# Transformer layer: grouped self-attention with rotary embedding, cross-attention, quantised linear

A Trainium2 kernel in raw Bass, and a series of changes to it. Each change is traced through the code, then its result is given.

The kernel runs self-attention over eight rows, then cross-attention over eight key heads by eight rows, then a linear layer, with the activations kept in on-chip memory. Each engine has its own program: the sync engine loads and stores, the tensor engine multiplies and transposes into PSUM, the scalar engine takes exponentials and high parts, the vector engine takes maxima, copies and low parts, and gpsimd does helper arithmetic on SBUF. `split_matmuls` forms a precise product from high and low parts with three matmuls per chunk. In self-attention `steps` walks the rows, and within a row the tensor engine interleaves the scores, transposes and values of eight key heads with the next row's projections and the previous row's output. Ordering between engines comes from counted semaphores, whose awaited counts are mostly computed from the row and head numbers.

## The inputs

The reference program's inputs, by name, type and shape:

~~~text
x: float32 [8, 128, 512]
ctx_4096: float32 [8, 128, 512]
L0_attn_Wq: float32 [512, 512]
L0_attn_Wk: float32 [128, 512]
L0_attn_Wv: float32 [128, 512]
L0_attn_Wo: float32 [512, 512]
L0_xattn_Wq: float32 [512, 4096]
L0_xattn_Wk: float32 [512, 1024]
L0_xattn_Wv: float32 [512, 1024]
L0_xattn_Wo: float32 [4096, 512]
L0_xattn_q_norm_w: float32 [128]
L0_xattn_k_norm_w: float32 [128]
L0_ffn_weight_q4: int32 [8192, 16]
L0_ffn_weight_scale: float32 [8192, 1]
L0_ffn_bias: float32 [512]
~~~

## The kernel

This version passes the check below. Parts that the changes do not touch are left out, as marked.

~~~python
from contextlib import ExitStack
import concourse.bass as bass
from concourse import mybir
ALU = mybir.AluOpType
ACT = mybir.ActivationFunctionType
AX = mybir.AxisListType
F32 = mybir.dt.float32
F32R = mybir.dt.float32r
BF16 = mybir.dt.bfloat16
I32 = mybir.dt.int32
P = 128
B, S, D = 8, 128, 512
C = D // P
H, KVH, HD = 32, 8, 16
G = H // KVH
HALF = HD // 2
XKVH, XG, XD = 8, 4, 128
KV = 2 * S
LN_EPS, RMS_EPS = 1e-5, 1e-6
NEG = -3.3895313892515355e38
WARM_UP = 24
def wait(eng, sem, count):
    if not (isinstance(count, int) and count <= 0):
        eng.wait_ge(sem, count)
def wait_apart(eng, sem, count, started):
    if not isinstance(count, int):
        count = eng.snap(count)
    eng.wait_ge(started, 1)
    wait(eng, sem, count)
def f32(ap):
    return ap.bitcast(F32)
def steps(eng, count, body):
    body(0)
    with eng.Fori(1, count - 2) as step:
        body(step)
    body(count - 2)
    body(count - 1)
def exists(row):
    return not isinstance(row, int) or 0 <= row < B
def split_matmuls(pe, out, parts, start=True, stop=True):
    terms = [(a, b) for lh, ll, rh, rl in parts for a, b in ((lh, rh), (lh, rl), (ll, rh))]
    for i, (lhsT, rhs) in enumerate(terms):
        mm = pe.matmul(out, lhsT, rhs, start=start and i == 0, stop=stop and i == len(terms) - 1)
    return mm
def self_attention(nc, mem, io):
    with ExitStack() as ctx:
        def sb(name, shape, dt=F32):
            return ctx.enter_context(nc.sbuf_tensor(name, shape, dt))
        def ps(name, shape=(P, 512)):
            return ctx.enter_context(nc.psum_tensor(name, list(shape), F32))
        def signals(names):
            return [ctx.enter_context(nc.semaphore(name)) for name in names.split()]
# ... lines 53 to 65 left out
        rstd2 = sb("a_rstd2", [P, 1])
        xn = sb("a_xn", [P, D])
        xnT = [sb(f"a_xnT_{x}", [P, C, S], F32R) for x in ("hi", "lo")]
        xn2 = sb("a_xn2", [P, D])
        rot_c = sb("rot_c", [P, H + KVH, HD])
        rot_s = sb("rot_s", [P, H + KVH, HD])
        rot = sb("rot", [P, H + KVH, HD])
        q_stack = sb("q_stack", [P, H, 4, HD], F32R)
        k_stack = sb("k_stack", [P, KVH, 4, 2, HD], F32R)
        qT = sb("a_qT", [P, H // 2, S], F32R)
        kT = sb("a_kT", [P, KVH, 2, S], F32R)
        v_sb = sb("a_v", [P, KVH, HD])
        v_pad = sb("a_v_pad", [P, KVH, KVH * HD + HD])
        neg_max = sb("a_neg_max", [P, 2, G])
        total = sb("a_total", [P, H])
        inv = sb("a_inv", [P, H])
        p = sb("a_p", [P, 2, G, S])
        pT = sb("a_pT", [P, 2, G, S])
        inv_wide = sb("a_inv_wide", [P, G, KVH, HD])
        invT = sb("a_invT", [P, G, S])
        o = sb("a_o", [P, G, S])
        oT = [sb(f"a_oT_{x}", [P, G, S], F32R) for x in ("hi", "lo")]
        acc, xT, cT, ident, minus_half = mem["x"], mem["xT"], mem["cT"], mem["ident"], mem["minus_half"]
        ps_s = [mem["ps_kv"], mem["ps_q"]]
        ps_pT = [ps(f"a_ps_pT{i}") for i in range(2)]
        ps_o = ps("a_ps_o")
        ps_t = ps("a_ps_t")
        ps_u = ps("a_ps_u")
        ps_w = ps("a_ps_w")
        x0_in, x_in, wkv_in, tab_in, wo_in, ctx_in, *wq_in = signals("x0_in x_in awkv_in tab_in awo_in ctx_in awq0_in awq1_in")
        (xnT_ps, q_ps, kv_ps, qT_ps, kT_ps, s_ps, pT_ps, pv_ps, invT_ps, y_ps, x2T_ps) = signals(
            "xnT_ps q_ps kv_ps qT_ps kT_ps s_ps pT_ps pv_ps invT_ps y_ps x2T_ps")
        exp_done, xn_hi, q_hi, qT_sb, invT_sb, o_hi, x2_hi = signals("exp_done xn_hi q_hi qT_sb invT_sb o_hi x2_hi")
# ... lines 99 to 108 left out
        def _(sp):
            sp.dma_start(acc[:, 0:2, :], io["x"][0:2].rearrange("b s d -> s b d")).then_inc(x0_in, 16)
            for c in (0, 2):
                sp.dma_start(raw_qo[:, c:c + 2, :], io["a_wq"][:, c:c + 2, :]).then_inc(wq_in[c // 2], 16)
            sp.dma_start(raw_kv[:], io["a_wkv"]).then_inc(wkv_in, 16)
            sp.dma_start(cos[:], io["cos"]).then_inc(tab_in, 16)
            sp.dma_start(sin[:], io["sin"]).then_inc(tab_in, 16)
            sp.dma_start(acc[:, 2:B, :], io["x"][2:B].rearrange("b s d -> s b d")).then_inc(x_in, 16)
            sp.wait_ge(w_lo, 2)
            sp.dma_start(raw_qo[:], io["a_wo"]).then_inc(wo_in, 16)
            def step(n):
                wait(sp, ctx_lo, n)
                sp.dma_start(ctx_raw[:], io["ctxT"][bass.ds(n, 1)].rearrange("o p w -> p (o w)")).then_inc(ctx_in, 16)
                if isinstance(n, int) and n == B - 2:
                    sp.dma_start(norm_w[:, 0:1], io["q_norm"]).then_inc(norm_in, 16)
                    sp.dma_start(norm_w[:, 1:2], io["k_norm"]).then_inc(norm_in, 16)
                    sp.wait_ge(wo_lo, 1)
                    sp.wait_ge(wkv_lo, 1)
                    sp.dma_start(raw_kv[:].rearrange("p c n -> p (c n)"), io["x_wkv"][0]).then_inc(xw_in, 16)
                    sp.dma_start(raw_qo[:].rearrange("p c n -> p (c n)"), io["x_wq"][0]).then_inc(xw_in, 16)
            steps(sp, B, step)
        @block.gpsimd
        def _(pool):
# ... lines 132 to 146 left out
            pool.wait_ge(wkv_hi, 1)
            pool.tensor_tensor(wkv[1][:], raw_kv[:], f32(wkv[0][:]), ALU.subtract).then_inc(wkv_lo, 1)
            pool.memset(kT[:].bitcast(F32), 0.0).then_inc(zeroed, 1)
            pool.memset(v_pad[:], 0.0).then_inc(zeroed, 1)
            def rotate_queries(m):
                pool.wait_ge(roped, 2 * m + 1)
                wait(pool, q_lo, m)
                pool.tensor_tensor(rot[:, 0:H, :], rot_c[:, 0:H, :], rot_s[:, 0:H, :], ALU.add).then_inc(rot_ok, 1)
            def rotate_keys(m):
                pool.wait_ge(roped, 2 * m + 2)
                wait(pool, kT_ps, 2 * m)
                pool.tensor_tensor(rot[:, H:, :], rot_c[:, H:, :], rot_s[:, H:, :], ALU.add).then_inc(rot_ok, 1)
                c, s, keys = (t[:, H:, :].unsqueeze(2).broadcast_to([P, KVH, 4, HD]) for t in (rot_c, rot_s, rot))
# ... lines 160 to 164 left out
            def rstd_2(n):
                wait_apart(pool, moments2_ok, n + 1, zeroed)
                pool.tensor_scalar(rstd2[:], moments2[:, 1:2], LN_EPS, None, ALU.add).then_inc(var2_eps, 1)
                wait_apart(pool, var2_eps, n + 1, zeroed)
                pool.tensor_tensor(rstd2[:], rstd2[:], minus_half[:, 0:1], ALU.pow).then_inc(rstd2_ok, 1)
# ... lines 170 to 198 left out
        def _(act):
            def xn_high(m):
                act.wait_ge(xnT_ps, m + 1)
                act.activation(xnT[0][:], ps_t[:], ACT.Copy).then_inc(xn_hi, 1)
            def queries_high(m):
                act.wait_ge(rot_ok, 2 * m + 1)
                wait(act, qT_ps, 4 * m)
                act.activation(q_stack[:, :, 0:2, :], rot[:, 0:H, :].unsqueeze(2).broadcast_to([P, H, 2, HD]),
                               ACT.Copy).then_inc(q_hi, 1)
            def query_tiles(m, i):
                act.wait_ge(qT_ps, 4 * m + i + 1)
                act.activation(qT[:, 4 * i:4 * i + 4, :], (ps_t if i % 2 else ps_u)[:], ACT.Copy).then_inc(qT_sb, 1)
            def exps(n, j):
                act.wait_ge(max_ok, KVH * n + j + 1)
                if j == 0:
                    wait(act, inv_ok, n)
                for g in range(G):
                    e = act.activation(p[:, j % 2, g, :], ps_s[j % 2][:, g * S:(g + 1) * S], ACT.Exp,
                                       bias=neg_max[:, j % 2, g:g + 1], accum_out=total[:, G * j + g:G * j + g + 1])
                e.then_inc(exp_done, 1)
            def inverse_transposed(n):
                act.wait_ge(invT_ps, n + 1)
                act.activation(invT[:], ps_u[:], ACT.Copy).then_inc(invT_sb, 1)
            def output_high(n):
                act.wait_ge(o_ok, n + 1)
                act.activation(oT[0][:], o[:], ACT.Copy).then_inc(o_hi, 1)
            def x2_high(n):
                act.wait_ge(x2T_ps, n + 1)
                act.activation(xT[0][:, :, bass.ds(n * S, S)], ps_t[:].rearrange("p (c s) -> p c s", c=C),
                               ACT.Copy).then_inc(x2_hi, 1)
            xn_high(0)
            act.wait_ge(wkv_in, 16)
            act.activation(wkv[0][:], raw_kv[:], ACT.Copy).then_inc(wkv_hi, 1)
            xn_high(1)
            queries_high(0)
# ... lines 234 to 262 left out
        def _(dve):
            def normalised(m):
                dve.wait_ge(rstd_ok, 1 if isinstance(m, int) and m < 2 else 2)
                wait(dve, xnT_ps, m)
                row = acc[:, bass.ds(m, 1), :].rearrange("p o d -> p (o d)")
                dve.tensor_scalar(xn[:], row, moments[:, bass.ds(m, 1), 0], rstd[:, bass.ds(m, 1)],
                                  ALU.subtract, ALU.mult).then_inc(xn_ok, 1)
            def xn_low(m):
                dve.wait_ge(xn_hi, m + 1)
                dve.tensor_tensor(xnT[1][:], ps_t[:].rearrange("p (c s) -> p c s", c=C), f32(xnT[0][:]),
                                  ALU.subtract).then_inc(xn_lo, 1)
# ... lines 274 to 276 left out
                def table(t, a, b):
                    return t[:, which, a:b].unsqueeze(1).broadcast_to([P, hi - lo, b - a])
# ... lines 279 to 282 left out
            def rope_queries(m):
                wait(dve, rot_ok, 2 * m - 1)
                rope(m, ps_u[:], q_ps, 0, H, 0)
            def rope_keys(m):
                wait(dve, k_hi, m)
                rope(m, ps_w[:, 0:KVH * HD], kv_ps, H, H + KVH, 1)
                wait(dve, v_padded, m)
                dve.tensor_copy(v_sb[:], ps_w[:, KVH * HD:2 * KVH * HD].rearrange("p (h d) -> p h d", d=HD)).then_inc(v_ok, 1)
            def queries_low(m):
                dve.wait_ge(q_hi, m + 1)
                dve.tensor_tensor(q_stack[:, :, 2:4, :], rot[:, 0:H, :].unsqueeze(2).broadcast_to([P, H, 2, HD]),
                                  f32(q_stack[:, :, 0:2, :]), ALU.subtract).then_inc(q_lo, 1)
            def key_tiles(m, i):
                dve.wait_ge(kT_ps, 2 * m + i + 1)
                for r in range(2):
                    rows = slice(64 * r, 64 * r + 64)
                    c = dve.tensor_copy(kT[rows, 4 * i:4 * i + 4, r, :],
                                        ps_w[rows, :].rearrange("p (h s) -> p h s", s=S))
                c.then_inc(kT_sb, 1)
            def pad_values(m):
                dve.wait_ge(v_ok, m + 1)
                wait(dve, pv_ps, KVH * m)
                dve.tensor_copy(v_pad[:, :, 0:HD], v_sb[:]).then_inc(v_padded, 1)
            def maxima(n, j):
                dve.wait_ge(s_ps, KVH * n + j + 1)
                dve.tensor_reduce(neg_max[:, j % 2, :], ps_s[j % 2][:].rearrange("p (g s) -> p g s", g=G),
                                  AX.X, ALU.max, negate=True).then_inc(max_ok, 1)
            def probs_transposed(n, j):
                dve.wait_ge(pT_ps, KVH * n + j + 1)
                dve.tensor_copy(pT[:, j % 2], ps_pT[j % 2][:].rearrange("p (g s) -> p g s", g=G)).then_inc(pT_sb, 1)
            def inverse_totals(n):
                dve.wait_ge(exp_done, KVH * (n + 1))
                dve.reciprocal(inv[:], total[:]).then_inc(inv_ok, 1)
                dve.wait_ge(inv_ok, n + 1)
                wait(dve, invT_ps, n)
                dve.tensor_copy(inv_wide[:], inv[:].rearrange("p (j g) -> p g j", g=G).unsqueeze(3)
                                .broadcast_to([P, G, KVH, HD])).then_inc(wide_ok, 1)
            def output(n):
                dve.wait_ge(invT_sb, n + 1)
                dve.wait_ge(pv_ps, KVH * (n + 1))
                dve.tensor_tensor(o[:], ps_o[:].rearrange("p (g s) -> p g s", g=G), invT[:], ALU.mult).then_inc(o_ok, 1)
            def output_low(n):
                dve.wait_ge(o_hi, n + 1)
                dve.tensor_tensor(oT[1][:], o[:], f32(oT[0][:]), ALU.subtract).then_inc(o_lo, 1)
            def residual(n):
                dve.wait_ge(y_ps, n + 1)
                row = acc[:, bass.ds(n, 1), :].rearrange("p o d -> p (o d)")
                dve.tensor_tensor(row, ps_w[:], row, ALU.add).then_inc(acc_ok, 1)
            def statistics_2(n):
                row = acc[:, bass.ds(n, 1), :].rearrange("p o d -> p (o d)")
                wait_apart(dve, acc_ok, n + 1, stats_ok)
                dve.bn_stats(stats2[:], row).then_inc(stats2_ok, 1)
                wait_apart(dve, stats2_ok, n + 1, stats_ok)
                dve.bn_aggr(moments2[:], stats2[:]).then_inc(moments2_ok, 1)
            def normalised_2(n):
                dve.wait_ge(rstd2_ok, n + 1)
                dve.tensor_scalar(xn2[:], acc[:, bass.ds(n, 1), :].rearrange("p o d -> p (o d)"), moments2[:, 0:1], rstd2[:, 0:1],
                                  ALU.subtract, ALU.mult).then_inc(xn2_ok, 1)
            def x2_low(n):
                dve.wait_ge(x2_hi, n + 1)
                dve.tensor_tensor(xT[1][:, :, bass.ds(n * S, S)], ps_t[:].rearrange("p (c s) -> p c s", c=C),
                                  f32(xT[0][:, :, bass.ds(n * S, S)]), ALU.subtract).then_inc(x2_lo, 1)
            dve.wait_ge(x0_in, 16)
            for b in range(2):
# ... lines 347 to 353 left out
            for c in range(2):
                half = slice(2 * c, 2 * c + 2)
                dve.wait_ge(wq_in[c], 16)
                dve.tensor_copy(wq[0][:, half, :], raw_qo[:, half, :]).then_inc(w_hi, 1)
                if c == 0:
                    xn_low(0)
                dve.wait_ge(w_hi, c + 1)
                dve.tensor_tensor(wq[1][:, half, :], raw_qo[:, half, :], f32(wq[0][:, half, :]), ALU.subtract).then_inc(w_lo, 1)
            normalised(1)
            dve.wait_ge(tab_in, 32)
# ... lines 364 to 367 left out
            dve.wait_ge(x_in, 16)
            def statistics(rows):
                for b in rows:
                    dve.bn_stats(stats[:, b, :], acc[:, b, :]).then_inc(stats_ok, 1)
# ... lines 372 to 381 left out
            def step(n):
                for j in range(KVH):
# ... lines 384 to 419 left out
                    if j in (1, 2) and isinstance(n, int) and n == B - 1:
                        dve.wait_ge(xw_in, 32)
                        dve.wait_ge(kv_ps, B)
                        w, raw = ((wkv, raw_kv), (wq, raw_qo))[j - 1]
                        dve.tensor_copy(w[0][:], raw[:]).then_inc(xw_hi, 1)
# ... lines 425 to 436 left out
        def _(pe):
            def xn_transposed(m):
                pe.wait_ge(xn_ok, m + 1)
                wait(pe, xn_lo, m)
                wait(pe, qT_sb, 4 * m - 4)
                for c in range(C):
                    mm = pe.transpose(ps_t[:, c * S:(c + 1) * S], xn[:, c * P:(c + 1) * P], ident[:])
                mm.then_inc(xnT_ps, 1)
            def project_queries(m):
                pe.wait_ge(xn_hi, m + 1)
                pe.wait_ge(xn_lo, m + 1)
                wait(pe, qT_sb, 4 * m - 1)
                wait(pe, invT_sb, m - 1)
                split_matmuls(pe, ps_u[:], [(xnT[0][:, c, :], xnT[1][:, c, :], wq[0][:, c, :], wq[1][:, c, :])
                                            for c in range(C)]).then_inc(q_ps, 1)
            def project_keys_values(m):
                wait(pe, kT_sb, 2 * m)
                split_matmuls(pe, ps_w[:, 0:2 * KVH * HD],
                              [(xnT[0][:, c, :], xnT[1][:, c, :], wkv[0][:, c, :], wkv[1][:, c, :])
                               for c in range(C)]).then_inc(kv_ps, 1)
            def query_tiles(m, i):
                if i == 0:
                    pe.wait_ge(roped, 2 * m + 1)
                    pe.wait_ge(q_lo, m + 1)
                if i == 1:
                    wait(pe, qT_sb, 4 * m)
                    if exists(m + 1):
                        pe.wait_ge(xn_lo, m + 2)
                if i == 2:
                    pe.wait_ge(qT_sb, 4 * m + 1)
                if i == 3:
                    pe.wait_ge(qT_sb, 4 * m + 2)
                    wait(pe, x2_lo, m - 1)
                tile = ps_t if i % 2 else ps_u
                for h in range(4):
# ... lines 472 to 474 left out
            def key_tiles(m, i):
                if i == 0:
                    pe.wait_ge(k_lo, m + 1)
                    pe.wait_ge(v_ok, m + 1)
                    wait(pe, acc_ok, m - 1)
                else:
                    pe.wait_ge(kT_sb, 2 * m + 1)
# ... lines 482 to 485 left out
            def scores(n, j):
                pe.wait_ge(qT_sb, 4 * n + j // 2 + 1)
                pe.wait_ge(kT_sb, 2 * n + j // 4 + 1)
                wait(pe, exp_done, KVH * n + j - 1)
                tile = ps_s[j % 2]
                pe.matmul(tile[:], ident16[:], mask[:].rearrange("p g s -> p (g s)"), start=True, stop=False)
                for h in range(2):
                    mm = pe.matmul(tile[:, 2 * h * S:(2 * h + 2) * S], qT[:, 2 * j + h, :],
                                   kT[:, j].rearrange("p r s -> p (r s)"), start=False, stop=h == 1)
                mm.then_inc(s_ps, 1)
            def probs_transposed(n, j):
                pe.wait_ge(exp_done, KVH * n + j + 1)
                wait(pe, pT_sb, KVH * n + j - 1)
                for g in range(G):
                    mm = pe.transpose(ps_pT[j % 2][:, g * S:(g + 1) * S], p[:, j % 2, g, :], ident[:])
                mm.then_inc(pT_ps, 1)
            def values(n, j):
                pe.wait_ge(pT_sb, KVH * n + j + 1)
                if j == 0:
                    pe.wait_ge(v_padded, n + 1)
                    wait(pe, o_ok, n)
                pe.matmul(ps_o[:], v_pad[:].rearrange("p j w -> p (j w)")[:, KVH * HD * j:KVH * HD * (j + 1)],
                          pT[:, j % 2].rearrange("p g s -> p (g s)"), start=j == 0, stop=j == KVH - 1).then_inc(pv_ps, 1)
            def inverse_transposed(n):
                pe.wait_ge(wide_ok, n + 1)
                if exists(n + 1):
                    pe.wait_ge(qT_sb, 4 * n + 7)
                else:
                    pe.wait_ge(invT_sb, n)
                for g in range(G):
                    mm = pe.transpose(ps_u[:, g * S:(g + 1) * S], inv_wide[:, g].rearrange("p j d -> p (j d)"), ident[:])
                mm.then_inc(invT_ps, 1)
            def project_output(n):
                pe.wait_ge(wo_lo, 1)
                pe.wait_ge(o_lo, n + 1)
                if exists(n + 2):
                    pe.wait_ge(v_ok, n + 3)
                else:
                    pe.wait_ge(kT_sb, 2 * B)
                    pe.wait_ge(acc_ok, n)
                split_matmuls(pe, ps_w[:], [(oT[0][:, g, :], oT[1][:, g, :], wo[0][:, g, :], wo[1][:, g, :])
                                            for g in range(G)]).then_inc(y_ps, 1)
# ... lines 528 to 545 left out
            for half in range(2):
                pe.wait_ge(w_lo, half + 1)
                mm = split_matmuls(pe, ps_u[:], [(xnT[0][:, c, :], xnT[1][:, c, :], wq[0][:, c, :], wq[1][:, c, :])
                                                 for c in (2 * half, 2 * half + 1)], start=half == 0, stop=half == 1)
            mm.then_inc(q_ps, 1)
            pe.wait_ge(wkv_lo, 1)
            project_keys_values(0)
# ... lines 553 to 555 left out
            query_tiles(0, 1)
            key_tiles(0, 0)
            query_tiles(0, 2)
            scores(0, 0)
            key_tiles(0, 1)
            def step(n):
                for j in range(KVH):
                    if j + 1 < KVH:
                        scores(n, j + 1)
                    elif exists(n + 1):
                        scores(n + 1, 0)
                    probs_transposed(n, j)
                    if j:
                        values(n, j - 1)
                    elif exists(n - 1):
                        values(n - 1, KVH - 1)
                    if j == 0 and exists(n + 1):
                        project_queries(n + 1)
                    if j == 1 and exists(n + 1):
                        project_keys_values(n + 1)
                    if j == 2 and exists(n + 2):
                        xn_transposed(n + 2)
                    if j == 3 and exists(n - 1):
                        project_output(n - 1)
                    if j == 0:
                        query_tiles(n, 3)
                    if j in (4, 5, 6) and exists(n + 1):
                        query_tiles(n + 1, j - 4)
                    if j in (5, 7) and exists(n + 1):
                        key_tiles(n + 1, (j - 5) // 2)
                    if j == 6 and exists(n - 1):
                        xn2_transposed(n - 1)
                    if j == 7:
                        inverse_transposed(n)
            steps(pe, B, step)
            values(B - 1, KVH - 1)
            pe.wait_ge(exp_done, KVH * B)
            pe.wait_ge(ctx_lo, B)
            pe.wait_ge(xw_lo, 2)
            for t, src in enumerate((cT, xT)):
                rows = [s[:].rearrange("p (c s) -> p c s", c=C) if s is cT[i] else s for i, s in enumerate(src)]
                mm = split_matmuls(pe, mem["ps_kv"][:, t * 2 * XD:(t + 1) * 2 * XD],
                                   [(rows[0][:, c, 0:S], rows[1][:, c, 0:S], wkv[0][:, c, :], wkv[1][:, c, :])
                                    for c in range(C)])
            mm.then_inc(mem["kv_ps"], 1)
            project_output(B - 1)
            split_matmuls(pe, mem["ps_q"][:], [(xT[0][:, c, 0:S], xT[1][:, c, 0:S], wq[0][:, c, :], wq[1][:, c, :])
                                               for c in range(C)]).then_inc(mem["q_ps"], 1)
            xn2_transposed(B - 1)
def cross_attention_and_linear(nc, mem, io):
    with ExitStack() as ctx:
        def sb(name, shape, dt=F32):
            return ctx.enter_context(nc.sbuf_tensor(name, shape, dt))
        def split(name, shape):
            return [sb(f"{name}_{x}", shape, F32R) for x in ("hi", "lo")]
        def ps(name):
            return ctx.enter_context(nc.psum_tensor(name, [P, 512], F32))
        def signals(names):
            return [ctx.enter_context(nc.semaphore(name)) for name in names.split()]
        NKV = 2 * XD
# ... lines 616 to 667 left out
            def head(j, first, last):
                for b in range(B):
                    body(j, b, B * j + b, first and b == 0, last and b == B - 1)
# ... lines 671 to 675 left out
        def _(sp):
            def load(raw, name, landed, j):
                sp.dma_start(raw[:].rearrange("p c n -> p (c n)"),
                             io[name][bass.ds(j, 1)].rearrange("o p n -> p (o n)")).then_inc(landed, 16)
            load(raw_wo, "x_wo", wo_in, 0)
            load(raw_wkv, "x_wkv", wkv_in, 1)
            load(raw_wq, "x_wq", wq_in, 1)
            sp.wait_ge(wo_lo, 1)
            load(raw_wo, "x_wo", wo_in, 1)
            with sp.Fori(2, XKVH) as j:
                sp.wait_ge(wkv_lo, j - 1)
                load(raw_wkv, "x_wkv", wkv_in, j)
                sp.wait_ge(wq_lo, j - 1)
                load(raw_wq, "x_wq", wq_in, j)
                sp.wait_ge(wo_lo, j)
                load(raw_wo, "x_wo", wo_in, j)
            sp.wait_ge(wq_lo, XKVH - 1)
            sp.dma_start(packed, io["q4"].rearrange("t p o -> p t o")).then_inc(packed_in, 16)
            for t in range(2):
                for g in range(8):
                    sp.dma_start(scale[16 * g:16 * g + 16, t, :],
                                 io["q4_scale"][8 * t + g:8 * t + g + 1, :].broadcast_to([16, D])).then_inc(scale_in, 16)
            sp.dma_start(f_bias[:], io["bias"].broadcast_to([P, D])).then_inc(bias_in, 16)
            for b in range(B):
                sp.wait_ge(out_ok, b + 1)
                sp.dma_start(io["out"][b], y[:, b % 2, :]).then_inc(stored[b % 2], 16)
            for done in stored:
                sp.wait_ge(done, 16 * B // 2)
        @block.gpsimd
        def _(pool):
            def weights_low(w, raw, hi, lo, count):
                pool.wait_ge(hi, count)
                for c in range(C):
                    i = pool.tensor_tensor(w[1][:, c, :], raw[:, c, :], f32(w[0][:, c, :]), ALU.subtract)
                i.then_inc(lo, 1)
            def rms(s, total, summed, out, mean, done):
                pool.wait_ge(summed, s + 1)
                pool.tensor_tensor(out[:], total[:], rms_eps[:, 0:out.shape[1]], ALU.add).then_inc(mean, 1)
                pool.wait_ge(mean, s + 1)
                pool.tensor_tensor(out[:], out[:], minus_half[:, 0:out.shape[1]], ALU.pow).then_inc(done, 1)
            def k_rms_step(s):
                rms(s, k_mean, k_mean_ok, k_rms, k_ms, k_rms_ok)
            def q_rms_step(s):
                rms(s, q_mean, q_mean_ok, q_rms, q_ms, q_rms_ok)
# ... lines 720 to 754 left out
            def row_rstd(b):
                pool.wait_ge(moments_ok, b + 1)
                pool.tensor_scalar(rstd[:, b:b + 1], moments[:, b, 1:2], LN_EPS, None, ALU.add).then_inc(var_eps, 1)
                pool.wait_ge(var_eps, b + 1)
                pool.tensor_tensor(rstd[:, b:b + 1], rstd[:, b:b + 1], minus_half[:, 0:1], ALU.pow).then_inc(rstd_ok, 1)
# ... lines 760 to 773 left out
        def _(act):
            def exps(s):
                for g in range(XG):
                    act.wait_ge(bias_ok, 2 * s + g // 2 + 1)
                    act.activation(p[:, g, :], ps_s[g // 2][:, g % 2 * KV:(g % 2 + 1) * KV], ACT.Exp, bias=bias[:, g:g + 1],
                                   scale=q_rms[:, g:g + 1], accum_out=total[:, g:g + 1]).then_inc(exp_done, 1)
# ... lines 780 to 786 left out
            def queries(s):
                act.wait_ge(q_ps, s + 1)
                act.activation(q_sb[:], ps_q[:].rearrange("p (g d) -> p g d", g=XG), ACT.Copy).then_inc(q_ok, 1)
            def query_sums(s):
                act.wait_ge(q_ok, s + 1)
                for g in range(XG):
                    i = act.activation(q_squares[:, g, :], q_sb[:, g, :], ACT.Square, scale=XD ** -0.5,
                                       accum_out=q_mean[:, g:g + 1])
                i.then_inc(q_mean_ok, 1)
            def probs_high(s):
                for t in range(2):
                    act.wait_ge(pT_ps, 2 * s + t + 1)
                    act.activation(pT[0][:, t], ps_pT[t][:].rearrange("p (g s) -> p g s", g=XG), ACT.Copy).then_inc(pT_hi, 1)
            def queries_keys_high(s):
                act.wait_ge(qT_ps, s + 1)
                act.activation(qT[0][:], ps_q[:].rearrange("p (g d) -> p g d", g=XG), ACT.Copy).then_inc(qT_hi, 1)
                act.wait_ge(kT_ps, s + 1)
                act.activation(kT[0][:], ps_kv[:, 0:KV], ACT.Copy, scale=key_scale[:, 0:1]).then_inc(kT_hi, 1)
            def output_high(s):
                act.wait_ge(o_ps, s + 1)
                act.activation(oT[0][:], ps_o[:].rearrange("p (g s) -> p g s", g=XG), ACT.Copy).then_inc(o_hi, 1)
            queries(0)
            keys_values(0, 0)
            queries_keys_high(0)
            query_sums(0)
            def xn_high(b):
                act.wait_ge(xnT_ps, b + 1)
                if b >= 2:
                    act.wait_ge(f_ps, b - 1)
                act.activation(xnT[b % 2][0], ps_xn[b][:].rearrange("p (c s) -> p c s", c=C), ACT.Copy).then_inc(xn_hi, 1)
# ... lines 817 to 838 left out
        def _(dve):
            def weights_high(j, w, raw, landed, count, used, hi):
                dve.wait_ge(landed, 16 * count)
                wait(dve, used, B * j)
                dve.tensor_copy(w[0][:], raw[:]).then_inc(hi, 1)
            def biases(s):
                for h in range(2):
# ... lines 846 to 850 left out
                    dve.wait_ge(q_rms_ok, s + 1)
                    dve.tensor_tensor(bias[:, two], neg_max[:, two], q_rms[:, two], ALU.mult).then_inc(bias_ok, 1)
            def probs(s):
                for h in range(2):
                    two = slice(2 * h, 2 * h + 2)
                    dve.wait_ge(exp_done, XG * s + 2 * h + 2)
                    dve.reciprocal(inv[:, two], total[:, two]).then_inc(inv_ok, 1)
                    dve.wait_ge(inv_ok, 2 * s + h + 1)
                    for g in range(2 * h, 2 * h + 2):
# ... lines 860 to 867 left out
            def probs_low(s):
                for t in range(2):
                    dve.wait_ge(pT_hi, 2 * s + t + 1)
                    dve.tensor_tensor(pT[1][:, t], ps_pT[t][:].rearrange("p (g s) -> p g s", g=XG), f32(pT[0][:, t]),
                                      ALU.subtract).then_inc(pT_lo, 1)
            def queries_keys_low(s):
                dve.wait_ge(qT_hi, s + 1)
                dve.tensor_tensor(qT[1][:], ps_q[:].rearrange("p (g d) -> p g d", g=XG), f32(qT[0][:]),
                                  ALU.subtract).then_inc(qT_lo, 1)
                dve.wait_ge(kT_hi, s + 1)
                dve.scalar_tensor_tensor(kT[1][:], ps_kv[:, 0:KV], key_scale[:, 0:1], f32(kT[0][:]), ALU.mult,
                                         ALU.subtract).then_inc(kT_lo, 1)
            def residual(s, b):
                dve.wait_ge(y_ps, s + 1)
                dve.tensor_tensor(acc[:, b, :], ps_y[:], acc[:, b, :], ALU.add).then_inc(acc_ok, 1)
            def output_low(s):
                dve.wait_ge(o_hi, s + 1)
                dve.tensor_tensor(oT[1][:], ps_o[:].rearrange("p (g s) -> p g s", g=XG), f32(oT[0][:]),
                                  ALU.subtract).then_inc(o_lo, 1)
            keys_values(0, 0)
            queries_keys_low(0)
# ... lines 889 to 900 left out
            def statistics(b):
                dve.wait_ge(acc_ok, (XKVH - 1) * B + b + 1)
                dve.bn_stats(stats[:, b, :], acc[:, b, :]).then_inc(stats_ok, 1)
                dve.wait_ge(stats_ok, b + 1)
                dve.bn_aggr(moments[:, b, :], stats[:, b, :]).then_inc(moments_ok, 1)
# ... lines 906 to 913 left out
            def xn_low(b):
                dve.wait_ge(xn_hi, b + 1)
                dve.tensor_tensor(xnT[b % 2][1], ps_xn[b][:].rearrange("p (c s) -> p c s", c=C), f32(xnT[b % 2][0]),
                                  ALU.subtract).then_inc(xn_lo, 1)
            def out_row(b):
                dve.wait_ge(f_ps, b + 1)
                dve.wait_ge(base_ok, b + 1)
                if b >= 2:
                    dve.wait_ge(stored[b % 2], 16 * (b // 2))
                dve.tensor_tensor(y[:, b % 2, :], ps_f[b][:], base[:, b % 2, :], ALU.add).then_inc(out_ok, 1)
# ... lines 924 to 953 left out
            out_row(0)
            for b in range(1, B):
                if b + 1 < B:
                    xn_low(b + 1)
                if b + 2 < B:
                    normalised(b + 2)
                if b == 1:
                    residual(XKVH * B - 1, B - 1)
                    statistics(B - 1)
                out_row(b)
        @block.tensor
        def _(pe):
            def project_keys_values(s, b, j):
                wait(pe, kT_lo, s)
                if not (isinstance(j, int) and j == 0):
                    pe.wait_ge(wkv_lo, j)
                rows = slice(b * S, (b + 1) * S)
                for t, src in enumerate((cT, xT)):
                    mm = split_matmuls(pe, ps_kv[:, t * NKV:(t + 1) * NKV],
                                       [(src[0][:, c, rows], src[1][:, c, rows], wkv[0][:, c, :], wkv[1][:, c, :])
                                        for c in range(C)])
                mm.then_inc(kv_ps, 1)
            def project_queries(s, b, j):
                wait(pe, qT_lo, s)
                if not (isinstance(j, int) and j == 0):
                    pe.wait_ge(wq_lo, j)
                rows = slice(b * S, (b + 1) * S)
                split_matmuls(pe, ps_q[:], [(xT[0][:, c, rows], xT[1][:, c, rows], wq[0][:, c, :], wq[1][:, c, :])
                                            for c in range(C)]).then_inc(q_ps, 1)
            def scores(s):
                pe.wait_ge(qT_lo, s + 1)
                pe.wait_ge(kT_lo, s + 1)
                wait(pe, exp_done, XG * s)
                for g in range(XG):
                    mm = split_matmuls(pe, ps_s[g // 2][:, g % 2 * KV:(g % 2 + 1) * KV],
                                       [(qT[0][:, g, :], qT[1][:, g, :], kT[0][:], kT[1][:])])
                    if g % 2:
                        mm.then_inc(s_ps, 1)
            def probs_transposed(s):
                pe.wait_ge(p_ok, 2 * s + 2)
                wait(pe, pT_lo, 2 * s)
                for t in range(2):
                    for g in range(XG):
                        mm = pe.transpose(ps_pT[t][:, g * S:(g + 1) * S], p[:, g, t * S:(t + 1) * S], ident[:])
                    mm.then_inc(pT_ps, 1)
            def queries_keys_transposed(s):
                pe.wait_ge(q_ok, s + 1)
                for g in range(XG):
                    mm = pe.transpose(ps_q[:, g * S:(g + 1) * S], q_sb[:, g, :], ident[:])
                mm.then_inc(qT_ps, 1)
                pe.wait_ge(v_lo, s + 1)
                pe.wait_ge(k_ok, s + 1)
                for t in range(2):
                    mm = pe.transpose(ps_kv[:, t * S:(t + 1) * S], k_sb[:, t, :], ident[:])
                mm.then_inc(kT_ps, 1)
            def project_output(s, j):
                pe.wait_ge(o_lo, s + 1)
                wait(pe, acc_ok, s)
                pe.wait_ge(wo_lo, j + 1)
                split_matmuls(pe, ps_y[:], [(oT[0][:, g, :], oT[1][:, g, :], wo[0][:, g, :], wo[1][:, g, :])
                                            for g in range(XG)]).then_inc(y_ps, 1)
            def values(s, b):
                pe.wait_ge(pT_lo, 2 * s + 2)
                split_matmuls(pe, ps_o[:], [(v[b % 2][0][:, t, :], v[b % 2][1][:, t, :],
                                             pT[0][:, t].rearrange("p g s -> p (g s)"), pT[1][:, t].rearrange("p g s -> p (g s)"))
                                            for t in range(2)]).then_inc(o_ps, 1)
# ... lines 1020 to 1031 left out
            def linear(b):
                pe.wait_ge(xn_lo, b + 1)
                pe.wait_ge(w_lo, 2)
                if b == 0:
                    pe.wait_ge(qT_lo, XKVH * B)
                if b == 1:
                    pe.wait_ge(exp_done, XG * XKVH * B - 2)
                if b >= 2:
                    pe.wait_ge(out_ok, b - 1)
                x = xnT[b % 2]
                split_matmuls(pe, ps_f[b][:], [(x[0][:, c, :], x[1][:, c, :], w[0][:, c, :], w[1][:, c, :])
                                               for c in range(C)]).then_inc(f_ps, 1)
            queries_keys_transposed(0)
            def step(j, b, s, first, last):
                scores(s)
                if last:
                    xn_transposed(0)
                    project_output(s - 1, j)
                if not last:
                    following = j + 1 if b == B - 1 else j
                    project_keys_values(s + 1, (b + 1) % B, following)
                    project_queries(s + 1, (b + 1) % B, following)
                probs_transposed(s)
                if not last:
                    queries_keys_transposed(s + 1)
                    if not first:
                        project_output(s - 1, j - 1 if b == 0 else j)
                else:
                    xn_transposed(1)
                    linear(0)
                values(s, b)
            heads(pe, step)
            xn_transposed(2)
            linear(1)
# ... lines 1066 to 1070 left out
def build(nc, io):
    with ExitStack() as ctx:
        def sb(name, shape, dt=F32):
            return ctx.enter_context(nc.sbuf_tensor(name, shape, dt))
        mem = {
# ... lines 1076 to 1085 left out
            "ps_q": ctx.enter_context(nc.psum_tensor("ps_q", [P, 512], F32)),
            "ps_kv": ctx.enter_context(nc.psum_tensor("ps_kv", [P, 512], F32)),
            "q_ps": ctx.enter_context(nc.semaphore("b_q_ps")),
            "kv_ps": ctx.enter_context(nc.semaphore("b_kv_ps")),
# ... lines 1090 to 1092 left out
def kernel(**inputs):
    import numpy as np
    import concourse.bacc as bacc
    from concourse.bass_utils import run_bass_kernel_spmd as run
    a = {k: np.asarray(v) for k, v in inputs.items()}
    inv_freq = (1.0 / np.float32(10000.0) ** (np.arange(0, HD, 2, dtype=np.float32) / np.float32(HD))).astype(np.float32)
    angle = np.outer(np.arange(S, dtype=np.float32), inv_freq).astype(np.float32)
    cos, sin = np.cos(angle), np.sin(angle)
    cos, sin = np.concatenate([cos, cos], 1), np.concatenate([-sin, sin], 1)
    key_scale = np.float32(1 / np.sqrt(HD))
    laid = {
        "x": a["x"],
        "ctxT": a["ctx_4096"].reshape(B * S, C, P).transpose(1, 2, 0).reshape(C, P, 2, 512).transpose(0, 2, 1, 3).reshape(2 * C, P, 512),
        "a_wq": a["L0_attn_Wq"].T.reshape(C, P, D).transpose(1, 0, 2),
        "a_wkv": np.concatenate([a[w].T.reshape(C, P, KVH * HD) for w in ("L0_attn_Wk", "L0_attn_Wv")], 2).transpose(1, 0, 2),
        "a_wo": a["L0_attn_Wo"].T.reshape(KVH, G, HD, D).transpose(0, 2, 1, 3).reshape(P, G, D),
        "x_wq": a["L0_xattn_Wq"].reshape(C, P, XKVH, XG * XD).transpose(2, 1, 0, 3).reshape(XKVH, P, C * XG * XD),
        "x_wkv": np.concatenate([a[w].reshape(C, P, XKVH, XD).transpose(2, 1, 0, 3) for w in ("L0_xattn_Wk", "L0_xattn_Wv")],
                                3).reshape(XKVH, P, 2 * C * XD),
        "x_wo": a["L0_xattn_Wo"].reshape(XKVH, XG, XD, D).transpose(0, 2, 1, 3).reshape(XKVH, P, XG * D),
        "q4": a["L0_ffn_weight_q4"].reshape(D, 2 * P, 1).transpose(1, 2, 0).reshape(2, P, D),
        "q4_scale": a["L0_ffn_weight_scale"].reshape(D, D // 32).T,
        "bias": a["L0_ffn_bias"].reshape(1, D),
        "q_norm": a["L0_xattn_q_norm_w"].reshape(XD, 1),
        "k_norm": a["L0_xattn_k_norm_w"].reshape(XD, 1),
        "cos": np.stack([cos, cos * key_scale], 1).astype(np.float32),
        "sin": np.stack([sin, sin * key_scale], 1).astype(np.float32),
    }
    nc = bacc.Bacc("TRN2", target_bir_lowering=False, num_devices=1)
    arrays, io = {}, {}
    for name, array in laid.items():
        arrays["in_" + name] = np.ascontiguousarray(array)
        dt = mybir.dt.from_np(array.dtype)
        io[name] = nc.dram_tensor("in_" + name, array.shape, dt, kind="ExternalInput").ap()
    io["out"] = nc.dram_tensor("out_0", (B, S, D), F32, kind="ExternalOutput").ap()
# ... lines 1128 to 1130 left out
~~~

## The check

Each version is built for the chip and then run in the instruction-level simulator with its race detector on. The run must end, and the outputs must be finite and agree with the reference within bounds. A version can fail by a data race (a PSUM bank conflict among them), a semaphore race, a deadlock, NaN or inf, wrong values, a read of memory that it has not written, or a refusal by the build. The simulator fills memory that was never written with NaN and refuses most reads of bytes that still belong to an earlier tile.

## Change 1, to the kernel above

~~~diff
--- before.py
+++ after.py
@@ -75,15 +75,16 @@
         qT = sb("a_qT", [P, H // 2, S], F32R)
         kT = sb("a_kT", [P, KVH, 2, S], F32R)
         v_sb = sb("a_v", [P, KVH, HD])
-        v_pad = sb("a_v_pad", [P, KVH, KVH * HD + HD])
+        v_pad = sb("a_v_pad", [P, 2 * (P + HD)])
         neg_max = sb("a_neg_max", [P, 2, G])
         total = sb("a_total", [P, H])
         inv = sb("a_inv", [P, H])
         p = sb("a_p", [P, 2, G, S])
-        pT = sb("a_pT", [P, 2, G, S])
+        pT = sb("a_pT", [P, 6, G, S])
+        pT_of = (0, 1, 2, 3, 4, 5, 2, 3)
         inv_wide = sb("a_inv_wide", [P, G, KVH, HD])
         invT = sb("a_invT", [P, G, S])
-        o = sb("a_o", [P, G, S])
+        o = invT
         oT = [sb(f"a_oT_{x}", [P, G, S], F32R) for x in ("hi", "lo")]
         acc, xT, cT, ident, minus_half = mem["x"], mem["xT"], mem["cT"], mem["ident"], mem["minus_half"]
         ps_s = [mem["ps_kv"], mem["ps_q"]]
@@ -212,12 +213,14 @@
                 act.wait_ge(max_ok, KVH * n + j + 1)
                 if j == 0:
                     wait(act, inv_ok, n)
+                at = G * (2 * (j % 4) + j // 4)
                 for g in range(G):
                     e = act.activation(p[:, j % 2, g, :], ps_s[j % 2][:, g * S:(g + 1) * S], ACT.Exp,
-                                       bias=neg_max[:, j % 2, g:g + 1], accum_out=total[:, G * j + g:G * j + g + 1])
+                                       bias=neg_max[:, j % 2, g:g + 1], accum_out=total[:, at + g:at + g + 1])
                 e.then_inc(exp_done, 1)
             def inverse_transposed(n):
                 act.wait_ge(invT_ps, n + 1)
+                wait(act, o_lo, n)
                 act.activation(invT[:], ps_u[:], ACT.Copy).then_inc(invT_sb, 1)
             def output_high(n):
                 act.wait_ge(o_ok, n + 1)
@@ -301,15 +304,18 @@
                 c.then_inc(kT_sb, 1)
             def pad_values(m):
                 dve.wait_ge(v_ok, m + 1)
-                wait(dve, pv_ps, KVH * m)
-                dve.tensor_copy(v_pad[:, :, 0:HD], v_sb[:]).then_inc(v_padded, 1)
+                wait(dve, pv_ps, 2 * m)
+                halves = v_pad[:].rearrange("p (h w) -> p h w", h=2)[:, :, 0:P].rearrange("p h (c w) -> p h c w", c=4)
+                dve.tensor_copy(halves[:, :, :, 0:HD], v_sb[:].rearrange("p (h c) d -> p h c d", h=2)).then_inc(v_padded, 1)
             def maxima(n, j):
                 dve.wait_ge(s_ps, KVH * n + j + 1)
                 dve.tensor_reduce(neg_max[:, j % 2, :], ps_s[j % 2][:].rearrange("p (g s) -> p g s", g=G),
                                   AX.X, ALU.max, negate=True).then_inc(max_ok, 1)
             def probs_transposed(n, j):
                 dve.wait_ge(pT_ps, KVH * n + j + 1)
-                dve.tensor_copy(pT[:, j % 2], ps_pT[j % 2][:].rearrange("p (g s) -> p g s", g=G)).then_inc(pT_sb, 1)
+                if j in (2, 6):
+                    wait(dve, pv_ps, 2 * n + j // 4)
+                dve.tensor_copy(pT[:, pT_of[j]], ps_pT[j % 2][:].rearrange("p (g s) -> p g s", g=G)).then_inc(pT_sb, 1)
             def inverse_totals(n):
                 dve.wait_ge(exp_done, KVH * (n + 1))
                 dve.reciprocal(inv[:], total[:]).then_inc(inv_ok, 1)
@@ -319,7 +325,7 @@
                                 .broadcast_to([P, G, KVH, HD])).then_inc(wide_ok, 1)
             def output(n):
                 dve.wait_ge(invT_sb, n + 1)
-                dve.wait_ge(pv_ps, KVH * (n + 1))
+                dve.wait_ge(pv_ps, 2 * (n + 1))
                 dve.tensor_tensor(o[:], ps_o[:].rearrange("p (g s) -> p g s", g=G), invT[:], ALU.mult).then_inc(o_ok, 1)
             def output_low(n):
                 dve.wait_ge(o_hi, n + 1)
@@ -499,13 +505,16 @@
                 for g in range(G):
                     mm = pe.transpose(ps_pT[j % 2][:, g * S:(g + 1) * S], p[:, j % 2, g, :], ident[:])
                 mm.then_inc(pT_ps, 1)
-            def values(n, j):
-                pe.wait_ge(pT_sb, KVH * n + j + 1)
-                if j == 0:
+            def values(n, h):
+                pe.wait_ge(pT_sb, KVH * n + 4 * h + 4)
+                if h == 0:
                     pe.wait_ge(v_padded, n + 1)
                     wait(pe, o_ok, n)
-                pe.matmul(ps_o[:], v_pad[:].rearrange("p j w -> p (j w)")[:, KVH * HD * j:KVH * HD * (j + 1)],
-                          pT[:, j % 2].rearrange("p g s -> p (g s)"), start=j == 0, stop=j == KVH - 1).then_inc(pv_ps, 1)
+                for c in range(4):
+                    at = P * h + 32 * c
+                    mm = pe.matmul(ps_o[32 * c:32 * c + 32, :], v_pad[:, at:at + 32], pT[:, pT_of[4 * h + c]].rearrange("p g s -> p (g s)"),
+                                   start=h == 0, stop=h == 1, tile_position=(0, 32 * c))
+                mm.then_inc(pv_ps, 1)
             def inverse_transposed(n):
                 pe.wait_ge(wide_ok, n + 1)
                 if exists(n + 1):
@@ -565,10 +574,10 @@
                     elif exists(n + 1):
                         scores(n + 1, 0)
                     probs_transposed(n, j)
-                    if j:
-                        values(n, j - 1)
-                    elif exists(n - 1):
-                        values(n - 1, KVH - 1)
+                    if j == 4:
+                        values(n, 0)
+                    elif j == 0 and exists(n - 1):
+                        values(n - 1, 1)
                     if j == 0 and exists(n + 1):
                         project_queries(n + 1)
                     if j == 1 and exists(n + 1):
@@ -588,7 +597,7 @@
                     if j == 7:
                         inverse_transposed(n)
             steps(pe, B, step)
-            values(B - 1, KVH - 1)
+            values(B - 1, 1)
             pe.wait_ge(exp_done, KVH * B)
             pe.wait_ge(ctx_lo, B)
             pe.wait_ge(xw_lo, 2)
@@ -1105,7 +1114,7 @@
         "ctxT": a["ctx_4096"].reshape(B * S, C, P).transpose(1, 2, 0).reshape(C, P, 2, 512).transpose(0, 2, 1, 3).reshape(2 * C, P, 512),
         "a_wq": a["L0_attn_Wq"].T.reshape(C, P, D).transpose(1, 0, 2),
         "a_wkv": np.concatenate([a[w].T.reshape(C, P, KVH * HD) for w in ("L0_attn_Wk", "L0_attn_Wv")], 2).transpose(1, 0, 2),
-        "a_wo": a["L0_attn_Wo"].T.reshape(KVH, G, HD, D).transpose(0, 2, 1, 3).reshape(P, G, D),
+        "a_wo": a["L0_attn_Wo"].T.reshape(2, 4, G, HD, D).transpose(1, 0, 3, 2, 4).reshape(P, G, D),
         "x_wq": a["L0_xattn_Wq"].reshape(C, P, XKVH, XG * XD).transpose(2, 1, 0, 3).reshape(XKVH, P, C * XG * XD),
         "x_wkv": np.concatenate([a[w].reshape(C, P, XKVH, XD).transpose(2, 1, 0, 3) for w in ("L0_xattn_Wk", "L0_xattn_Wv")],
                                 3).reshape(XKVH, P, 2 * C * XD),
~~~

The change computes values as two sets of four 32-column tiles, gives pT six slots, reorders total and a_wo, and lets o share invT's bytes. Two things are to be checked: whether the v_pad columns that values reads place each head on the ps_o rows that total and a_wo assume, and whether every pT slot and invT is fully read before it is rewritten.

`pad_values` puts head 4h + c at column 144h + 32c of `v_pad`, sixteen wide, among memset zeros. `values(n, h)` reads 32 columns from 128h + 32c: the head fills the first sixteen for h = 0 and the last sixteen for h = 1. Head j so lands on the sixteen `ps_o` rows of block `2 * (j % 4) + j // 4`. `total` uses the same block, and `a_wo` is laid out as row 32c + 16h + d, so the orders agree. Each tile starts and accumulates in its own quadrant, and the Trainium skill's PSUM page makes such groups independent.

`pv_ps` gains two per row. The wait before j = 6, at 2n + 1, covers `values(n, 0)`, which read slots 2 and 3, and also slots 0 and 1 for the next row. The wait before j = 2, at 2n, covers `values(n - 1, 1)`, which read slots 4, 5, 2 and 3. `output` works in place; `wait(act, o_lo, n)` then holds the next write of `invT` behind `output_low(n - 1)`, itself behind `o_hi`.

Verdict: it passes the check.

Result: the version passed the check.

## Change 2, to the kernel above

~~~diff
--- before.py
+++ after.py
@@ -565,10 +565,10 @@
                     elif exists(n + 1):
                         scores(n + 1, 0)
                     probs_transposed(n, j)
-                    if j:
-                        values(n, j - 1)
-                    elif exists(n - 1):
-                        values(n - 1, KVH - 1)
+                    if j == 4:
+                        values(n, 0)
+                    elif j == 0 and exists(n - 1):
+                        values(n - 1, 1)
                     if j == 0 and exists(n + 1):
                         project_queries(n + 1)
                     if j == 1 and exists(n + 1):
~~~

The change makes step on the tensor engine call values(n, 0) at j == 4 and values(n - 1, 1) at j == 0, in place of one call per j. Two things are to be checked: whether pv_ps still reaches the counts that output and pad_values await, and whether the calls to values for a row accumulate all KVH heads into ps_o, from start to stop.

`values` still adds one to `pv_ps` per call, and a row now gets two calls, while `output(n)` awaits `KVH * (n + 1)`, which is 8 for row 0, and `pad_values(1)` awaits 8 too. The calls in `step` pass 0 and 1 as `j`, so in every row before the last `ps_o` gets two of eight heads and no `stop=j == KVH - 1`. Neither place holds, but both are met later: in the kernel above `pv_ps` reaches 8 only through `values(0, KVH - 1)`, which waits for `pT_sb` at 8, so both vector waits stand behind row 0's eighth copy into `pT`.

`pT` has two slots, picked by `j % 2`. At j == 4 of row 0 the tensor engine issues `probs_transposed(0, 4)`, which brings `pT_ps` to 5, and only then `values(0, 0)`, which reads slot 0. The vector engine's copy for head 4 waits for `pT_ps` at 5 and writes slot 0. That count covers no matmul issued after it, so the write can overlap the read: a data race on `pT`.

Verdict: it fails with a data race.

Result: the version failed with a data race.

~~~text
RaceCondition: Single-core race (core 0)
WRITE(a_pT) without proper synchronization with prior op READ(a_pT) which is PE instruction #159, but this WRITE is only synchronized with PE instructions through #158.
Prior Instruction I-1188 :  PE Matmult wait:S[v_padded]>=1 out=[dt.float32@a_ps_o_set:[[512, 128], [1, 512]]] in=[dt.float32@a_pT_set:[[1024, 128], [1, 512]], dt.float32@a_v_pad_set:[[1152, 128], [1, 128]]] start_tensor_calc=True stop_tensor_calc=False tile_size=(128, 128) tile_position=(0, 0)  update:S[pv_ps]++1
Current Instruction I-638 : DVE TensorCopy wait:S[pT_ps]>=5 out=[dt.float32@a_pT_set:[[1024, 128], [1, 512]]] in=[dt.float32@a_ps_pT0_set:[[512, 128], [1, 512]]]  update:S[pT_sb]++1
~~~

## Change 3, to the kernel above

~~~diff
--- before.py
+++ after.py
@@ -319,7 +319,7 @@
                                 .broadcast_to([P, G, KVH, HD])).then_inc(wide_ok, 1)
             def output(n):
                 dve.wait_ge(invT_sb, n + 1)
-                dve.wait_ge(pv_ps, KVH * (n + 1))
+                dve.wait_ge(pv_ps, 2 * (n + 1))
                 dve.tensor_tensor(o[:], ps_o[:].rearrange("p (g s) -> p g s", g=G), invT[:], ALU.mult).then_inc(o_ok, 1)
             def output_low(n):
                 dve.wait_ge(o_hi, n + 1)
~~~

The change lowers the pv_ps count that output awaits from KVH * (n + 1) to 2 * (n + 1). Two things are to be checked: whether the awaited pv_ps count implies that values(n, KVH - 1) has finished accumulating into ps_o, and whether the wait on invT_sb orders output after any matmul into ps_o that this count leaves out.

Every `values(n, j)` call adds one to `pv_ps`, so row n brings it from 8n to 8n + 8, and `values(n, KVH - 1)` supplies the last of these. `output(n)` now awaits 2(n + 1). For row 0 that is 2, reached by `values(0, 1)` with heads 2 to 7 still to accumulate; for later rows 2(n + 1) is no more than 8n + 2. The count does not imply the last matmul.

`invT_sb` at n + 1 follows `invT_ps`, which the tensor engine signals from `inverse_transposed(n)` at j == 7 of step n. By then it has issued `values(n, j - 1)` up to head 6, and the Trainium skill's TensorE page has matmuls complete in program order, so heads 0 to 6 are covered. `values(n, 7)` is issued at j == 0 of step n + 1, or behind `steps` for the last row, after that signal, and it waits only for `pT_sb`. Neither wait in `output(n)` orders it after this write, so the vector engine can read the bank of `ps_o` while the tensor engine writes it, in all four quadrants: a bank collision.

Verdict: it fails with a data race.

Result: the version failed with a data race.

~~~text
PsumBankConflict: PSUM bank conflict (core 0): DVE READ(a_ps_o) and the earlier PE WRITE(a_ps_o) both use PSUM bank 4, partitions 0-31, and nothing orders them: the earlier instruction is PE instruction #218 and engine DVE is only synchronized with PE instructions through #217. Two engines may not access one 2048-byte PSUM bank within the same 32-partition quadrant at the same time, reads included and whether or not their bytes overlap (here partitions 0-127 on PE and 0-127 on DVE): the bank is one single-ported RAM per partition and the hardware does not arbitrate. On trn2 the NEFF runs to completion and NRT reports TRAINIUM_NC_ERROR_TYPE_PSUM_COLLISION (NRT_EXEC_COMPLETED_WITH_ERR, code 1004), a colliding read can return corrupted data and a colliding Activation or DVE write is mostly dropped; measured for every pairing of a PE write, an Activation read or write and a DVE read or write in one block, clean across quadrants and across banks. Order the two with a semaphore wait, or put them on different banks. (neuron-cc's scheduler fences such pairs, in a pass concourse does not run; Tile serializes the accesses to each PSUM bank.)
[cut]
~~~

## Change 4, on top of change 1

~~~diff
--- before.py
+++ after.py
@@ -220,7 +220,6 @@
                 e.then_inc(exp_done, 1)
             def inverse_transposed(n):
                 act.wait_ge(invT_ps, n + 1)
-                wait(act, o_lo, n)
                 act.activation(invT[:], ps_u[:], ACT.Copy).then_inc(invT_sb, 1)
             def output_high(n):
                 act.wait_ge(o_ok, n + 1)
~~~

The change removes the scalar engine's wait on o_lo from inverse_transposed, so that only invT_ps is awaited before invT, whose bytes o shares, is written. Two things are to be checked: whether invT_ps at n + 1 implies that output_low(n - 1) has finished reading o, and whether output_high(n - 1) has also finished its read of o before that write.

On the tensor engine `inverse_transposed(n)` stands at j == 7 of step n and brings `invT_ps` to n + 1. In the same step, at j == 3, `project_output(n - 1)` runs whenever row n - 1 exists, and its `pe.wait_ge(o_lo, n + 1)` then asks for count n. Matmuls start in program order by the Trainium skill's TensorE page, so the transposes behind that wait start after `o_lo` has reached n. `output_low(n - 1)` supplies that increment on completion, with its read of `o` done. For n = 0 no earlier `o` exists.

`output_low(n - 1)` itself opens with `dve.wait_ge(o_hi, n + 1)`, count n for this row, and `output_high(n - 1)` increments `o_hi` once its own read of `o` has completed. `output(n - 1)`, which read `invT` and wrote `o`, lies further back behind `o_ok`. The chain is `o_ok`, `o_hi`, `o_lo`, then `invT_ps`, one increment each per row. The wait on `invT_ps` therefore puts the scalar engine's write of `invT` after both reads.

Verdict: it passes the check.

Result: the version passed the check.

## Change 5, on top of change 1

~~~diff
--- before.py
+++ after.py
@@ -213,10 +213,9 @@
                 act.wait_ge(max_ok, KVH * n + j + 1)
                 if j == 0:
                     wait(act, inv_ok, n)
-                at = G * (2 * (j % 4) + j // 4)
                 for g in range(G):
                     e = act.activation(p[:, j % 2, g, :], ps_s[j % 2][:, g * S:(g + 1) * S], ACT.Exp,
-                                       bias=neg_max[:, j % 2, g:g + 1], accum_out=total[:, at + g:at + g + 1])
+                                       bias=neg_max[:, j % 2, g:g + 1], accum_out=total[:, G * j + g:G * j + g + 1])
                 e.then_inc(exp_done, 1)
             def inverse_transposed(n):
                 act.wait_ge(invT_ps, n + 1)
~~~

The change makes exps write each head's sums to total at column G * j again, leaving the tiled values and the reordered a_wo as they are. Two things are to be checked: whether the head order that inv_wide takes from total matches the head order of the ps_o rows that output multiplies by invT, and whether every column of total is written before inverse_totals reads it.

In the version it starts from, `values(n, h)` writes `ps_o[32 * c:32 * c + 32, :]` for head 4h + c. The `v_pad` window has that head in its first sixteen columns for h = 0 and in its last sixteen for h = 1. The sixteen-row blocks of `ps_o` therefore hold heads 0, 4, 1, 5, 2, 6, 3, 7. `exps` now fills `total` at `G * j`, and `inverse_totals` takes `"p (j g) -> p g j"` and repeats each block over HD = 16 columns, so the row blocks of `invT` hold heads 0 to 7 in plain order. `output` multiplies row by row: rows 16 to 31 pair head 4's values with head 1's reciprocal. Only blocks 0 and 7 agree.

The ranges `G * j` to `G * j + 3` cover all 32 columns, and `inverse_totals` waits for `exp_done` at `KVH * (n + 1)`, so `total` is complete when read. `a_wo` follows the order of `ps_o` and cannot undo the mix. Six of eight key heads are scaled by a foreign softmax sum, so the output values are wrong.

Verdict: it gives wrong values.

Result: the version gave wrong values.

~~~text
output 0 (8, 128, 512): relative error 5.667e-02 (under 2e-2 is asked for); farthest at (1, 41, 368): -3.1880550384521484 for 0.2534759044647217
~~~
